# A change to a kernel

A Trainium2 kernel in raw Bass. Each change is traced through the code before it is run; then its result is given, and at the end why.

## The inputs

The reference program's inputs, by name, type and shape:

~~~text
x: float32 [1024, 512]
src: int32 [16384]
dst: int32 [16384]
edge_weight: float32 [16384]
L0_gnn_W: float32 [512, 512]
L0_gnn_bias: float32 [512]
L0_ffn_Wg: float32 [64, 512]
L0_ffn_bg: float32 [64]
L0_ffn_gamma: float32 [64, 512]
L0_ffn_beta: float32 [64, 512]
L0_ffn_W1: float32 [64, 512, 256]
L0_ffn_b1: float32 [64, 256]
L0_ffn_W3: float32 [64, 512, 256]
L0_ffn_b3: float32 [64, 256]
L0_ffn_W2: float32 [64, 256, 512]
L0_ffn_b2: float32 [64, 512]
L0_ffn_gs: float32 [512]
L0_ffn_bs: float32 [512]
L0_ffn_Ws1: float32 [512, 32]
L0_ffn_bs1: float32 [32]
L0_ffn_Ws3: float32 [512, 32]
L0_ffn_bs3: float32 [32]
L0_ffn_Ws2: float32 [32, 512]
L0_ffn_bs2: float32 [512]
~~~

## The kernel

This version passes the check below. Parts that the changes do not touch are left out, as marked.

~~~python
import numpy as np
import concourse.bass as bass
from concourse import mybir
from contextlib import ExitStack
N, D = 1024, 512
EDGES = 16384
EXPERTS, HID, HS = 64, 256, 32
EPS = 1e-5
P = 128
NB = N // P
DC = D // P
HC = HID // P
TILES = EDGES // P
WIN = 16
QUAD = 4
QUADS = TILES // QUAD
# ... lines 17 to 23 stand in the diff
PAIRS = EXPERTS // 2
OVER = 2 * N // CAP
REC = 2
RING = 8
SLOTS = RING // 2 + 2
XG, AHEAD = 4, 4
YS = 4
NOWHERE = 60000.0
def moe_gnn(nc, x, src, dst, ew, W, bias, Wg, bg, gamma, beta, W1, b1, W3, b3, W2, b2,
            gs, bs, Ws1, bs1, Ws3, bs3, Ws2, bs2, out):
# ... lines 34 to 36 left out
    AX = mybir.AxisListType.X
    ds = bass.ds
    ctx = ExitStack()
    with ctx:
# ... lines 41 to 45 left out
        slots = nc.dram_tensor("slots", (EXPERTS * LIST + P, REC), f32).ap()
        totals = nc.dram_tensor("totals", (2 * N, D), f32).ap()
        w13 = sb("w13", [P, RING, 2, DC, HID])
        w2 = sb("w2", [P, RING, HC, D])
        X = sb("X", [P, NB, D])
        A = sb("A", [P, (N + WIN) * 8])
        HW = sb("HW", [P, NB, D])
        GW = sb("GW", [P, DC, D])
        osl = sb("osl", [P, 2, 8, P])
        M = sb("M", [P, 2, QUAD, P])
        xh = sb("xh", [P, 2, D])
        xhT = sb("xhT", [P, 2, DC, P])
        AT = sb("AT", [P, 2, NB, P])
        eT = sb("eT", [P, 3, P])
        wrow = sb("wrow", [1, 2 * TILES + 2 * QUADS])
        neg_base = wrow[:, 0:TILES]
# ... lines 62 to 65 left out
        ident = sb("ident", [P, P])
        ones = sb("ones", [P, P])
        iota = sb("iota", [P, P])
# ... lines 69 to 71 left out
        mv = sb("mv", [P, NB, 2])
        rstd = sb("rstd", [P, NB])
        gT = sb("gT", [P, DC, EXPERTS])
        bT = sb("bT", [P, DC, EXPERTS])
        b13T = sb("b13T", [P, 2, HC, EXPERTS])
        R = sb("R", [P, DC, P])
        bc = sb("bc", [P, P])
        gs4 = sb("gs4", [P, 2, DC])
        small = sb("small", [P, 256])
        raw_wg, raw_g, raw_b = AT[0:64, 0, 0:4, :], AT[0:64, 0, 4:8, :], AT[0:64, 1, 0:4, :]
        raw_b13 = AT[0:64, 1, 4:8, :]
        edge_src, edge_dst = xhT[:, 0, 0, :].bitcast(i32), xhT[:, 0, 1, :].bitcast(i32)
        edge_w = xhT[:, 0, 2, :]
        d8 = xhT[:, 0, 3, :].bitcast(i32)
        shi = xhT[:, 1, 0, :].bitcast(i32)
        slo = xhT[:, 1, 1, :].bitcast(i32)
        key = xhT[:, 1, 2, :]
# ... lines 89 to 95 stand in the diff
        quad_max, sum_row = M[0:1, 1, 0, 0:QUADS], M[0:1, 1, 1, :]
        spread, over_most, reach, general = (M[0:1, 1, 2, i:i + 1] for i in range(4))
        reach_i = M[0:1, 1, 2, 4:5].bitcast(i32)
        biasB = M[:, 0, :, :].rearrange("p a b -> p (a b)")
        stackB = M[0:97, 1, :, :].rearrange("p a b -> p (a b)")
        route_buf = osl[:, :, :, :].rearrange("p a b c -> p (a b c)")
        nx = [route_buf[:, 512:1024], xh[:, 0, :]]
        tmp = route_buf[:, 1024:1536]
        nxT = [xhT[:, i, :, :] for i in range(2)]
# ... lines 105 to 108 left out
        oh = [GW[:, 0, 128 * i:128 * i + 128].rearrange("p (k e) -> p k e", k=2) for i in range(2)]
        Mk = [GW[:, 1, 64 * i:64 * i + 64] for i in range(2)]
        C = GW[:, 1, 128:192]
        picked = GW[:, 1, 192:320].rearrange("p (k e) -> p k e", k=2)
        hsig = GW[:, 1, 320:352]
        slot = GW[:, 1, 352:352 + 2 * NB].bitcast(i32).rearrange("p (s k) -> p s k", k=2)
        weighted = GW[:, 1, 384:448]
        stack = [route_buf[:, 128 * i:128 * i + 97] for i in range(2)]
        before = GW[:, 0, 256:384]
        place = [a.rearrange("p (k n) -> p k n", k=2) for a in (GW[:, 0, 384:512], eT[:, 2, :])]
        value = [a.rearrange("p (k a e) -> p k a e", k=2, a=REC) for a in (
            route_buf[:, 256:512], eT[:, 0:2, :].rearrange("p a t -> p (a t)"))]
        listed = GW[:, 1, 448:512]
        other = route_buf[:, 1856:1920]
        shifted = stats[:, 0:NB * 2 * REC].rearrange("p (s k a) -> p s k a", k=2, a=REC)
        stackT = [GW[0:97, 2 + i // 4, 128 * (i % 4):128 * (i % 4) + 128] for i in range(NB)]
        SLOT_W = 2 * 2 * DC * HID
        SLOT = SLOT_W + 2 * HC * D
        in_A, in_HW, in_AT = A[:, 0:SLOT], HW[:, :, :].rearrange("p b d -> p (b d)"), AT[:, :, :, :].rearrange("p a k n -> p (a k n)")
        up_flat = [w13[:, 2 * v:2 * v + 2, :, :, :].rearrange("p e k c h -> p (e k c h)") for v in range(RING // 2)] + [
            in_A[:, 0:SLOT_W], in_HW]
        down_flat = [w2[:, 2 * v:2 * v + 2, :, :].rearrange("p e m d -> p (e m d)") for v in range(RING // 2)] + [
            in_A[:, SLOT_W:SLOT], in_AT]
        up_w = [a.rearrange("p (e k c h) -> p e k c h", e=2, k=2, c=DC) for a in up_flat]
        down_w = [a.rearrange("p (e m d) -> p e m d", e=2, m=HC) for a in down_flat]
        OS = PAIRS % SLOTS
        xg = [A[:, SLOT + 512 * i:SLOT + 512 * i + 512] for i in range(XG)]
        o = SLOT + 512 * XG
        TOK = A[:, o:o + PAIRS].bitcast(i32)
        DST = A[:, o + PAIRS:o + 2 * PAIRS].bitcast(i32)
        TOKDST = A[:, o:o + 2 * PAIRS].bitcast(i32)
        over_list = A[:, o + 64:o + 66]
        over_idx = A[:, o + 66:o + 68].bitcast(i32)
        ysb = [route_buf[:, 0:512], route_buf[:, 512:1024], GW[:, 2, :], GW[:, 3, :]]
        sl = [route_buf[:, 1024 + 256 * i:1280 + 256 * i].rearrange("p (m t) -> p m t", m=HC) for i in range(2)]
        hT = [route_buf[:, 1536 + 256 * i:1792 + 256 * i].rearrange("p (m t) -> p m t", m=HC) for i in range(2)]
        xe = [xhT[:, i, :, :] for i in range(2)]
        hraw = [xh[:, i, :] for i in range(2)]
# ... lines 147 to 151 left out
        first = tables[0:64, 2:4]
# ... lines 153 to 156 left out
        after = tables[0:64, 48:80]
# ... lines 158 to 178 left out
        bank = [ctx.enter_context(nc.psum_tensor(f"bank{i}", [P, 512], f32)) for i in range(8)]
# ... lines 180 to 182 left out
        edges_in, gw_in, raw_in, small_in, ws_in = (sem(s) for s in (
            "edges_in", "gw_in", "raw_in", "small_in", "ws_in"))
        x_in = [sem(f"x_in{i}") for i in range(4)]
        late_in = sem("late_in")
        consts = sem("consts")
        sentinel_out = sem("sentinel_out")
        dve_chain = sem("dve_chain")
# ... lines 190 to 193 left out
        slo_ready, base_ready, base_ps = sem("slo_ready"), sem("base_ready"), sem("base_ps")
        raw_transposed = sem("raw_transposed")
        raw_evac = sem("raw_evac")
        wsb_ready = sem("wsb_ready")
        sums_done = sem("sums_done")
        stats_ready = sem("stats_ready")
        rstd_ready = sem("rstd_ready")
        xh_ready = sem("xh_ready")
        xhT_ps = sem("xhT_ps")
        xhT_ready = sem("xhT_ready")
        hw_ps = sem("hw_ps")
        hw_ready = sem("hw_ready")
        key_copied, osl_chain, m_pool = sem("key_copied"), sem("osl_chain"), sem("m_pool")
        osl_ready = sem("osl_ready")
        m_ready = sem("m_ready")
        quad_done = [sem("first_quad_done"), sem("second_quad_done")]
        a_chain, zeroed = sem("a_chain"), sem("zeroed")
# ... lines 211 to 245 left out
        def hold(engine):
            engine.sem_inc(held, 1)
        W1v = W1.rearrange("e (p c) h -> p e (c h)", c=DC)
        W3v = W3.rearrange("e (p c) h -> p e (c h)", c=DC)
        W2v = W2.rearrange("e (p m) d -> p e (m d)", m=HC)
        block = ctx.enter_context(nc.Block())
        @block.sync
        def _(sp):
            edge_view = [a.rearrange("(t p) -> t p", p=P) for a in (dst, src, ew)]
            for to, a in zip((edge_dst, edge_src, edge_w), edge_view):
# ... lines 256 to 277 stand in the diff
            def load_up(j, v):
                for k, W13v in enumerate((W1v, W3v)):
                    sp.dma_start(of_kind(up_flat[v], k), W13v[:, 2 * j:2 * j + 2, :]).then_inc(w13_in[v], 16)
# ... lines 281 to 286 stand in the diff
            sp.dma_start(biasB, bias.partition_broadcast(P)).then_inc(late_in, 16)
            sp.dma_start(stackB[0:64, :], b2).then_inc(late_in, 16)
            sp.dma_start(stackB[64:96, :], Ws2).then_inc(late_in, 16)
            sp.dma_start(stackB[96:97, :], bs2.unsqueeze(0)).then_inc(late_in, 16)
            lists = slots[0:EXPERTS * LIST, :].rearrange("(j h n) r -> j h (n r)", h=2, n=LIST)
            for s in range(NB):
                sp.wait_ge(nx_ready, s + 1)
                sp.dma_start(nx_rows[s * P:(s + 1) * P, :], nx[s % 2]).then_inc(nx_out[s % 2], 16)
                if s == NB - 4:
                    sp.wait_ge(at_ps, 2 * NB)
                    load_up(RING // 2, RING // 2)
                    load_down(RING // 2, RING // 2)
                if s == NB - 2:
# ... lines 300 to 302 left out
                    sp.dma_start(L, lists[:, :, 0:CAP * REC]).then_inc(list_in, 16)
                if s == NB - 1:
                    sp.wait_ge(out_ps, NB)
                    load_up(RING // 2 + 1, RING // 2 + 1)
                    load_down(RING // 2 + 1, RING // 2 + 1)
            def load_over(t):
                for h in range(2):
                    at = sp.value_load(over_at[0:1, ds(2 * t + h, 1)], min_val=0, max_val=EXPERTS * CHUNKS)
                    sp.dma_start(over_list[CAP * h:CAP * h + CAP, :], slots[ds(at * CAP, CAP), :]).then_inc(over_in, 16)
            def load_over_up(t):
                for h in range(2):
                    e = sp.value_load(over_expert[0:1, ds(2 * t + h, 1)], min_val=0, max_val=EXPERTS - 1)
                    for k, W13v in enumerate((W1v, W3v)):
                        sp.dma_start(of_kind(up_flat[OS], k)[:, h, :], W13v[:, ds(e, 1), :].rearrange("p a n -> p (a n)")).then_inc(w13_in[OS], 16)
            def load_over_down(t):
                for h in range(2):
                    e = sp.value_load(over_expert[0:1, ds(2 * t + h, 1)], min_val=0, max_val=EXPERTS - 1)
                    sp.dma_start(down_flat[OS].rearrange("p (e n) -> p e n", e=2)[:, h, :],
                                 W2v[:, ds(e, 1), :].rearrange("p a n -> p (a n)")).then_inc(w2_in[OS], 16)
# ... lines 322 to 338 left out
            with sp.If(R2 > 1):
                with sp.Fori(1, R2) as t:
                    sp.wait_ge(y_ps, t + PAIRS)
                    hold(sp)
# ... lines 343 to 348 left out
            hold(sp)
            sp.wait_ge(y_ps, sp.snap(R2 + PAIRS))
            hold(sp)
            for s in range(NB):
                sp.dma_start(back[s], totals.rearrange("(k n) d -> n k d", k=2)[s * P:(s + 1) * P, :, :]).then_inc(back_in[s], 16)
            for s in range(NB):
                sp.wait_ge(x_final, s + 1)
                sp.dma_start(out[s * P:(s + 1) * P, :], X[:, s, :]).then_inc(out_done, 16)
            sp.wait_ge(out_done, 16 * NB)
        @block.gpsimd
        def _(pool):
            g = nc.gpsimd
            g.memset(ones[:, :], 1.0).then_inc(consts, 1)
            pool.wait_ge(consts, 1)
            g.affine_select(out=ident[:, :], in_=ones[:, :], pattern=[[-1, P]], compare_op=ALU.is_equal,
                            fill=0.0, base=0, channel_multiplier=1).then_inc(consts, 1)
            g.iota(iota[:, :], pattern=[[1, P]], base=0, channel_multiplier=0,
                   allow_small_or_imprecise_dtypes=True).then_inc(consts, 1)
# ... lines 367 to 377 stand in the diff
                ins.then_inc(pool_chain, 1)
                pool.wait_ge(pool_chain, pool_n[0])
            def inverse_deviations(blocks, n):
                pool.wait_ge(stats_ready, n)
                c = slice(blocks[0], blocks[-1] + 1)
# ... lines 383 to 388 stand in the diff
                half = (r * (NB // 2) + j) * 4
                for h in range(4):
                    if not first or h >= 2:
                        pool.wait_ge(m_pool, (half + (h - 1)) * 2)
                        hold(pool)
                    g.tensor_copy(key8[h % 2], eT[:, 0, ds(j * 32 + 8 * h, 8)]).then_inc(key_copied, 1)
# ... lines 395 to 419 stand in the diff
                with pool.Fori(1, R1) as r:
                    pool.wait_ge(win_chain, r * 6)
                    hold(pool)
                    with pool.Fori(0, NB // 2) as j:
                        pair(r, j, False)
            def scatter_records(s):
                pool.wait_ge(rec_ready, s + 1)
                if s == 0:
                    pool.wait_ge(sentinel_out, 16)
                    pool.wait_ge(consts, 8)
# ... lines 430 to 433 left out
            link(g.affine_select(out=before, in_=ones[:, :], pattern=[[1, P]], compare_op=ALU.is_gt,
                                 fill=0.0, base=0, channel_multiplier=-1))
            pool.wait_ge(consts, 8)
            link(g.tensor_scalar(shifted, rec, NOWHERE, None, ALU.subtract))
            def deviations(s):
                pool.wait_ge(mv1_ready, s + 1)
                g.tensor_scalar(ve[:, s, 0:1], mv1[:, s, 1:2], 1.0 + EPS, EPS * EPS, ALU.mult, ALU.add)
                link(g.tensor_scalar(ve[:, s, 1:2], mv1[:, s, 1:2], EPS, None, ALU.add))
                link(g.tensor_tensor(rs[:, s, :], ve[:, s, :], mhalf[:, :], ALU.pow))
                g.tensor_scalar(nm[:, s:s + 1], mv1[:, s, 0:1], rs[:, s, 0:1], -1.0, ALU.mult, ALU.mult).then_inc(nm_ready, 1)
                link(g.tensor_tensor(ratio[:, s:s + 1], ve[:, s, 0:1], rs[:, s, 0:1], ALU.mult))
                g.tensor_tensor(ratio[:, s:s + 1], ratio[:, s:s + 1], rs[:, s, 1:2], ALU.mult).then_inc(ratio_ready, 1)
            def values(t):
                i = t % 2
                pool.wait_ge(mk_ready, t + 1)
                g.tensor_tensor(value[i], oh[i].unsqueeze(2).broadcast_to([P, 2, REC, 64]),
                                shifted[:, t, :, :].unsqueeze(3).broadcast_to([P, 2, REC, 64]), ALU.mult).then_inc(value_ready, 1)
            def stacked(t):
# ... lines 452 to 456 left out
                g.tensor_tensor(hsig, vr[:, 64:96], sg, ALU.mult)
                g.tensor_scalar(weighted, oh[i][:, 0, :], share[:, t, 1:2], None, ALU.mult)
                link(g.tensor_scalar(other, oh[i][:, 1, :], share[:, t, 0:1], None, ALU.mult))
                g.tensor_tensor(stack[i][:, 64:96], hsig, vr[:, 96:128], ALU.mult)
# ... lines 461 to 497 left out
            with pool.If(R2 > 1):
                with pool.Fori(1, R2) as t:
                    pool.wait_ge(over_ready, t + 1)
                    hold(pool)
                    gather(over_idx[:, 0:1], 0)
                    pool.wait_ge(y_ready, t + (PAIRS + 1))
                    hold(pool)
                    scatter(over_idx[:, 1:2], 0)
# ... lines 506 to 512 stand in the diff
                for k in range(8):
                    ins = a.activation(osl[:, h % 2, k, :], iota[:, :], ACT.Abs, bias=eT[:, 1, ds(j * 32 + 8 * h + k, 1)])
# ... lines 515 to 554 stand in the diff
                        for h in range(4):
                            one_hots((r * (NB // 2) + j) * 4, j, h, False)
            def copy_a(s):
                if s >= 2:
                    act.wait_ge(out_ps, s - 1)
                for k in range(2):
                    act.wait_ge(at_ps, 2 * s + k + 1)
                    a.copy(AT[:, s % 2, 4 * k:4 * k + 4, :].rearrange("p k n -> p (k n)"),
                           bank[k][:, :]).then_inc(at_ready, 1)
            copy_a(0)
            for s in range(NB + 2):
                if s + 1 < NB:
                    copy_a(s + 1)
                if s >= 2:
                    act.wait_ge(vr_ready, s - 1)
                    a.activation(er[:, 0:64], er[:, 0:64], ACT.Exp, scale=-1.0).then_inc(er_ready, 1)
                    act.wait_ge(vs_ready, s - 1)
                    a.activation(er[:, 64:96], er[:, 64:96], ACT.Exp, scale=-1.0).then_inc(es_ready, 1)
                if 1 <= s <= NB:
# ... lines 574 to 578 left out
                    a.activation(nx[t % 2], X[:, t, :], ACT.Identity, scale=rs[:, t, 0:1], bias=nm[:, t:t + 1]).then_inc(nx_ready, 1)
# ... lines 580 to 582 left out
                    a.copy(nxT[t % 2].rearrange("p c n -> p (c n)"), bank[6][:, :]).then_inc(nxT_ready, 1)
            def hidden(j, b):
                act.wait_ge(h_ps, j + 1)
                a.copy(hraw[b], bank[2 + b][:, :]).then_inc(h_copied, 1)
            def silu(j, b, column):
                act.wait_ge(hT_ps, j + 1)
                for m in range(HC):
                    for h in range(2):
                        ins = a.activation(sl[b][:, m, CAP * h:CAP * h + CAP],
                                           bank[4][:, m * P + CAP * h:m * P + CAP * h + CAP], ACT.Silu,
                                           bias=b13T[:, 0, m, column(h)])
                ins.then_inc(sl_ready, 1)
            def result(j, b, i):
                act.wait_ge(y_ps, j + 1)
                a.copy(ysb[i], bank[6 + b][:, :]).then_inc(y_ready, 1)
            def over_column(t):
                at = [act.value_load(over_expert[0:1, ds(2 * t + h, 1)], min_val=0, max_val=EXPERTS - 1) for h in range(2)]
                return lambda h: ds(at[h], 1)
# ... lines 601 to 618 left out
            with act.If(R2 > 1):
                with act.Fori(1, R2) as t:
# ... lines 621 to 623 left out
                    hold(act)
                    silu(j, 0, column)
                    act.wait_ge(y_out[0], t * 16 + 16 * (PAIRS // YS))
                    hold(act)
                    result(j, 0, 0)
        @block.vector
        def _(dve):
# ... lines 631 to 642 left out
            def mean_and_variance(blocks):
                for b in blocks:
                    if b % 2 == 0:
                        dve.wait_ge(x_in[b // 2], 16)
                    c_st = mark(v.bn_stats(stats[:, 6 * b:6 * b + 6], X[:, b, :]))
                need(c_st)
# ... lines 649 to 654 stand in the diff
            c_lo = mark(v.tensor_scalar(slo, edge_src, P - 1, None, ALU.bitwise_and))
            need(c_d8)
            mark(v.tensor_reduce(mn, d8, AX, ALU.min))
            mark(v.tensor_reduce(mx, d8, AX, ALU.max))
# ... lines 659 to 661 left out
            v.tensor_scalar(slof, slo, -1.0, None, ALU.mult).then_inc(edge_prepped, 1)
            mean_and_variance(range(0, 2))
            dve.wait_ge(edges_transposed, 1)
            by_quad = lambda a: a.rearrange("a (q k) -> a q k", k=QUAD)
            of_quad = lambda a: a.unsqueeze(2).broadcast_to([1, QUADS, QUAD])
# ... lines 667 to 676 stand in the diff
            c_sum = mark(v.tensor_tensor(quad_max, quad_max, quad_min, ALU.subtract))
            need(c_spr)
            c_s = mark(v.tensor_reduce(spread, spread_row, AX, ALU.max))
            need(c_over)
# ... lines 681 to 686 left out
            v.scalar_tensor_tensor(neg_base, over_row, general, mn_row, ALU.mult, ALU.subtract).then_inc(base_ready, 1)
            c_at = mark(v.tensor_scalar(quad_at, quad_min, float(TOP), None, ALU.min))
            c_re = mark(v.tensor_tensor(reach_i, reach, general, ALU.mult))
            need(c_at)
            dve.wait_ge(base_ready, 1)
            c_t = mark(v.scalar_tensor_tensor(by_quad(sum_row), by_quad(neg_base), -1.0, of_quad(quad_at), ALU.mult, ALU.subtract))
# ... lines 693 to 697 left out
            dve.wait_ge(base_ps, 1)
            v.tensor_tensor(eT[:, 0, :], eT[:, 0, :], bank[1][:, 384:512], ALU.add).then_inc(edges_ready, 1)
# ... lines 700 to 702 left out
            def sums(r, j, q, start=False):
                done = dve.snap((r * (NB // 2) + j) * 4)
                at = dve.value_load(quad_at[0:1, ds(j * 8 + q, 1)], min_val=0, max_val=TOP)
                to = A[:, ds(at, QW)]
                dve.wait_ge(quad_done[q % 2], done + (q // 2 + 1))
                dve.wait_ge(a_chain, done * 2 + (q + 4))
# ... lines 709 to 724 stand in the diff
                        dve.wait_ge(raw_evac, 4)
                        for b in range(2, 4):
# ... lines 727 to 747 stand in the diff
            more = dve.snap(R1)
            with dve.If(more > 1):
                with dve.Fori(1, R1) as r:
                    w = dve.snap(r * 6)
                    v.tensor_scalar(eT[:, 0, :], eT[:, 0, :], float(P), None, ALU.subtract).then_inc(win_chain, 1)
                    v.tensor_scalar(neg_base, neg_base, float(TW), None, ALU.subtract).then_inc(win_chain, 1)
# ... lines 754 to 757 left out
                    v.scalar_tensor_tensor(by_quad(sum_row), by_quad(neg_base), -1.0, of_quad(quad_at),
                                           ALU.mult, ALU.subtract).then_inc(win_chain, 1)
                    dve.wait_ge(win_chain, w - 1)
                    v.tensor_scalar(tile_at, sum_row, float(QW - TW), None, ALU.min).then_inc(win_chain, 1)
                    dve.wait_ge(win_chain, w)
                    hold(dve)
                    all_pairs(r, False)
            dve.wait_ge(a_chain, R1 * QUADS + 4)
            dve.wait_ge(hw_ps, NB)
            dve.wait_ge(sums_done, 1)
            link(v.tensor_tensor(bc[:, 64:128], bc[:, 64:128], bank[7][:, 0:64], ALU.add))
            v.memset(C, 0.0).then_inc(edges_ready, 1)
            dve.wait_ge(edges_ready, 2)
            for i in range(2):
                ins = v.memset(stack[i][:, 96:97], 1.0)
            ins.then_inc(edges_ready, 1)
            def relu_add(s):
# ... lines 775 to 778 left out
                v.scalar_tensor_tensor(X[:, s, :], tmp, 0.0, X[:, s, :], ALU.max, ALU.add).then_inc(x1_ready, 1)
                dve.wait_ge(x1_ready, s + 1)
                link(v.bn_stats(st6, X[:, s, :]))
                v.bn_aggr(mv1[:, s, :], st6).then_inc(mv1_ready, 1)
            def route(t):
# ... lines 784 to 786 left out
                link(v.scalar_tensor_tensor(vr[:, 0:64], route_bank[t][:, 0:64], ratio[:, t:t + 1], bc[:, 0:64], ALU.mult, ALU.add))
# ... lines 788 to 793 left out
                link(v.tensor_scalar(gate, er[:, 0:64], 1.0, -2.0 ** -10, ALU.add, ALU.mult))
# ... lines 795 to 802 left out
                link(v.tensor_tensor(oh[i], iota[:, 0:64].unsqueeze(1).broadcast_to([P, 2, 64]),
# ... lines 804 to 806 left out
                v.tensor_scalar(share[:, t, :], m8[:, 0:2], rsum, None, ALU.mult).then_inc(share_ready, 1)
# ... lines 808 to 810 left out
            def rank(t):
                i = t % 2
                dve.wait_ge(rank_ps, t + 1)
                for k in range(2):
                    c_pos = mark(v.tensor_tensor_reduce(out=picked[:, k, :], in0=oh[i][:, k, :], in1=rank_bank[:, P:P + 64],
                                                        scale=1.0, scalar=0.0, op0=ALU.mult, op1=ALU.add,
                                                        accum_out=pos[:, k:k + 1]))
                need(c_pos)
                if t >= DRAM_BLOCKS:
                    v.tensor_tensor(place[i], iota[:, 0:64].unsqueeze(1).broadcast_to([P, 2, 64]),
                                    pos.unsqueeze(2).broadcast_to([P, 2, 64]), ALU.is_equal).then_inc(place_ready, 1)
                v.tensor_tensor(C, C, Mk[i], ALU.add).then_inc(c_ready, 1)
                v.scalar_tensor_tensor(slot[:, t, :], idf[i], float(LIST), pos, ALU.mult, ALU.add).then_inc(rec_ready, 1)
# ... lines 824 to 835 left out
            def add_shared(t):
                dve.wait_ge(z_ps, t + 1)
                v.tensor_tensor(X[:, t, :], X[:, t, :], z_bank[t][:, :], ALU.add).then_inc(z_added, 1)
# ... lines 839 to 860 left out
            def over_table():
# ... lines 862 to 869 left out
                v.scalar_tensor_tensor(chunk, after, expert_at, inside, ALU.add, ALU.mult).then_inc(chunk_ready, 1)
            def over_experts():
# ... lines 872 to 874 left out
                v.tensor_scalar(over_expert[0:1, :], over_expert[0:1, :], float(EXPERTS - 1), None, ALU.min).then_inc(tokens_ready, 1)
# ... lines 876 to 879 left out
            def rows(j, b):
                dve.wait_ge(xe_ps, j + 1)
                tokens = bank[b][:, :].rearrange("p (c h t) -> p c h t", c=DC, h=2)
                to = xe[b].rearrange("p c (h t) -> p c h t", h=2)
                link(v.tensor_tensor(to, tokens, gT[:, :, 2 * j:2 * j + 2].unsqueeze(3).broadcast_to([P, DC, 2, CAP]), ALU.mult))
                v.tensor_tensor(to, to, bT[:, :, 2 * j:2 * j + 2].unsqueeze(3).broadcast_to([P, DC, 2, CAP]), ALU.add).then_inc(xe_ready, 1)
            def over_rows(j, at):
                dve.wait_ge(xe_ps, j + 1)
                hold(dve)
                for h in range(2):
                    for c in range(DC):
                        ins = v.tensor_scalar(xe[0][:, c, CAP * h:CAP * h + CAP], bank[0][:, c * P + CAP * h:c * P + CAP * h + CAP],
                                              gT[:, c, ds(at[h], 1)], bT[:, c, ds(at[h], 1)], ALU.mult, ALU.add)
                ins.then_inc(xe_ready, 1)
            def product(j, b, column):
                dve.wait_ge(sl_ready, j + 1)
                for m in range(HC):
                    for h in range(2):
                        ins = v.scalar_tensor_tensor(hT[b][:, m, CAP * h:CAP * h + CAP],
                                                     bank[4][:, (HC + m) * P + CAP * h:(HC + m) * P + CAP * h + CAP],
                                                     b13T[:, 1, m, column(h)], sl[b][:, m, CAP * h:CAP * h + CAP],
                                                     ALU.add, ALU.mult)
                ins.then_inc(hT_ready, 1)
            def over_at_expert(t):
                return [dve.value_load(over_expert[0:1, ds(2 * t + h, 1)], min_val=0, max_val=EXPERTS - 1) for h in range(2)]
            rows(0, 0)
            for j in range(PAIRS + 1):
# ... lines 907 to 923 left out
                if j == PAIRS:
                    product(j, j % 2, lambda h: ds(at[h], 1))
# ... lines 926 to 928 left out
            with dve.If(R2 > 1):
                with dve.Fori(1, R2) as t:
# ... lines 931 to 935 left out
                    hold(dve)
                    product(j, 0, lambda h: ds(at_t[h], 1))
            for s in range(NB):
                dve.wait_ge(back_in[s], 16)
                link(v.scalar_tensor_tensor(X[:, s, :], back[s][:, 0, :], share[:, s, 1:2], X[:, s, :], ALU.mult, ALU.add))
                v.scalar_tensor_tensor(X[:, s, :], back[s][:, 1, :], share[:, s, 0:1], X[:, s, :], ALU.mult, ALU.add).then_inc(x_final, 1)
        @block.tensor
        def _(pe):
            t = nc.tensor
            pe.wait_ge(consts, 5)
            pe.wait_ge(edge_prepped, 1)
            t.transpose(bank[0][:, 0:P], key, ident[:, :])
            t.transpose(bank[0][:, P:2 * P], slof, ident[:, :])
# ... lines 949 to 956 stand in the diff
                flat = raw.rearrange("e c d -> e (c d)")
                for c in range(DC):
                    ins = t.transpose(bank[2 + i // 2][:, (i % 2) * 256 + 64 * c:(i % 2) * 256 + 64 * c + 64],
                                      flat[:, c:c + DC * (P - 1) + 1:DC], id64)
                if i == 1:
                    ins.then_inc(raw_transposed, 1)
            for i in range(2):
                flat = raw_b13[:, HC * i:HC * i + HC, :].rearrange("e c d -> e (c d)")
                for m in range(HC):
# ... lines 966 to 982 stand in the diff
                        _, at = nc.values_load_multi_w_load_instructions(
                            tile_at[0:1, ds(j * 32 + QUAD * q, QUAD)], engines=[mybir.EngineType.PE],
                            min_val=0, max_val=QW - TW, skip_runtime_bounds_check_because="DVE bounded them by min, and a tile's window starts after its quad's")
                        pe.wait_ge(m_pool, quad + (q + 1))
                        pe.wait_ge(m_ready, quad + (q + 1))
                        pe.wait_ge(zeroed, quad + (q + 1))
                        for k in range(QUAD):
# ... lines 990 to 1003 stand in the diff
                    hold(pe)
                    with pe.Fori(0, NB // 2) as j:
                        pair(r, j, False)
            pe.wait_ge(a_chain, R1 * QUADS + 4)
            hold(pe)
            A3 = A[:, :].rearrange("p (n s) -> p n s", s=8)
            def transpose_a(s):
                if s:
                    pe.wait_ge(at_ready, 2 * s)
                for k in range(NB):
                    ins = t.transpose(bank[k // 4][:, (k % 4) * P:(k % 4 + 1) * P], A3[:, k * P:(k + 1) * P, s], ident[:, :])
                    if k % 4 == 3:
                        ins.then_inc(at_ps, 1)
            def sum_messages(s, ks):
# ... lines 1018 to 1021 left out
                for k in ks:
                    if s == 0 and k == NB - 1:
                        pe.wait_ge(hw_ready, NB)
                    ins = t.matmul(bank[4 + s % 2][:, :], AT[:, s % 2, k, :], HW[:, k, :], start=(k == 0), stop=(k == NB - 1))
                if ks[-1] == NB - 1:
                    ins.then_inc(out_ps, 1)
            def transpose_nx(b):
# ... lines 1029 to 1031 left out
                for c in range(DC):
                    ins = t.transpose(bank[6][:, c * P:(c + 1) * P], nx[b % 2][:, c:c + DC * (P - 1) + 1:DC], ident[:, :])
                ins.then_inc(nxT_ps, 1)
            def route(b):
# ... lines 1036 to 1038 left out
                elif b < NB - 1:
                    pe.wait_ge(vs_ready, b)
                for c in range(DC):
                    ins = t.matmul(route_bank[b][:, 0:P], nxT[b % 2][:, c, :], R[:, c, :], start=(c == 0), stop=(c == DC - 1))
                ins.then_inc(route_ps, 1)
            def rank(b):
# ... lines 1045 to 1050 left out
                t.matmul(rank_bank[:, P:P + 64], ones[:, :], C, start=False, stop=True).then_inc(rank_ps, 1)
# ... lines 1052 to 1062 left out
            def transpose_list():
                pe.wait_ge(list_in, 16)
                for a in range(REC):
                    t.transpose(list_bank[:, 64 + PAIRS * a:64 + PAIRS * a + PAIRS], Lflat[:, a:a + REC * (P - 1) + 1:REC], ident[0:PAIRS, 0:PAIRS])
            def transpose_stack(b):
# ... lines 1068 to 1071 left out
                t.transpose(rank_bank[0:97, 0:P], stack[b % 2], ident[:, :]).then_inc(stack_ps, 1)
# ... lines 1073 to 1082 left out
            pe.wait_ge(wsb_ready, 1)
            pe.wait_ge(hw_ready, NB)
# ... lines 1085 to 1120 left out
            t.matmul(list_bank[0:64, 128:129], C, ones[:, 0:1], start=True, stop=True).then_inc(count_ps, 1)
# ... lines 1122 to 1158 left out
            t.matmul(bank[5][0:64, 1:2], ones[0:64, 0:64], extra, start=True, stop=True).then_inc(first_ps, 1)
            for j in range(PAIRS + 1):
# ... lines 1161 to 1170 left out
                if j == 0:
                    pe.wait_ge(chunk_ready, 1)
                    t.matmul(bank[5][0:1, 2:2 + OVER], ones[0:64, 0:1], chunk, start=True, stop=True).then_inc(chunk_ps, 1)
# ... lines 1174 to 1213 left out
~~~

## The check

Each version is built for the chip and then run in the instruction-level simulator with its race detector on. The run must end, and the outputs must be finite and agree with the reference within bounds. A version can fail by a data race, a semaphore race, a deadlock, NaN or inf, wrong values, a read of memory that it has not written, or a refusal by the build. The simulator fills memory that was never written with NaN and refuses most reads of bytes that still belong to an earlier tile.

## Change 1, to the kernel above

~~~diff
--- before.py
+++ after.py
@@ -17,7 +17,9 @@
 SPAN = 48
 TW, QW = WIN * 8, SPAN * 8
 TOP = (N + WIN) * 8 - QW
-POOL_M = 1
+A_DVE, A_POOL = 2600, 5400
+def pool_tiles(q, first):
+    return 2 if q % 2 and not (first and q < 4) else 1
 CAP = 64
 LIST = N
 CHUNKS = LIST // CAP
@@ -89,7 +91,7 @@
         slof = xhT[:, 1, 3, :]
         Ws = HW[:, NB - 1, 0:4 * 64].rearrange("p (c n) -> p c n", c=DC)
         Wsb = AT[:, 1, 4:6, :].rearrange("p a n -> p (a n)").rearrange("p (c n) -> p c n", c=DC)
-        sentinel = HW[:, 0:5, :].rearrange("p b d -> p (b d)")[:, 0:(EXPERTS * LIST + P) * REC // P]
+        sentinel = w13[:, RING - 2:RING, :, :, :].rearrange("p e k c h -> p (e k c h)")[:, 0:(EXPERTS * LIST + P) * REC // P]
         Mq = [M[:, 0, :, :], M[:, 1, :, :], AT[:, 0, 0:4, :], AT[:, 0, 4:8, :]]
         lohi = M[0:1, 0, 0:2, :]
         over_row, spread_row = M[0:1, 0, 2, :], M[0:1, 0, 3, :]
@@ -256,22 +258,13 @@
                 sp.dma_start(to, a).then_inc(edges_in, 16)
             xv = x.rearrange("(b p) d -> p b d", p=P)
             sp.dma_start(X[:, 0:2, :], xv[:, 0:2, :]).then_inc(x_in[0], 16)
-            v3 = "e (c d) -> e c d"
-            for to, a in ((raw_wg, Wg), (raw_g, gamma), (raw_b, beta)):
-                sp.dma_start(to, a.rearrange(v3, c=4)).then_inc(raw_in, 16)
-            sp.dma_start(raw_b13[:, 0:2, :], b1.rearrange(v3, c=HC)).then_inc(raw_in, 16)
-            sp.dma_start(raw_b13[:, 2:4, :], b3.rearrange(v3, c=HC)).then_inc(raw_in, 16)
-            sp.dma_start(gs4[:, 0, :], gs.rearrange("(p c) -> p c", c=DC)).then_inc(small_in, 16)
-            sp.dma_start(gs4[:, 1, :], bs.rearrange("(p c) -> p c", c=DC)).then_inc(small_in, 16)
+            sp.dma_start(GW[:, :, :], W.rearrange("(p c) n -> p c n", c=DC)).then_inc(gw_in, 16)
+            for i in range(1, 4):
+                sp.dma_start(X[:, 2 * i:2 * i + 2, :], xv[:, 2 * i:2 * i + 2, :]).then_inc(x_in[i], 16)
             sp.dma_start(bc[:, 0:64], bg.partition_broadcast(P)).then_inc(small_in, 16)
             sp.dma_start(bc[:, 64:96], bs1.partition_broadcast(P)).then_inc(small_in, 16)
             sp.dma_start(bc[:, 96:128], bs3.partition_broadcast(P)).then_inc(small_in, 16)
-            sp.dma_start(Ws[:, :, 0:32], Ws1.rearrange("(p c) n -> p c n", c=DC)).then_inc(ws_in, 16)
-            sp.dma_start(Ws[:, :, 32:64], Ws3.rearrange("(p c) n -> p c n", c=DC)).then_inc(ws_in, 16)
-            for i in range(1, 4):
-                sp.dma_start(X[:, 2 * i:2 * i + 2, :], xv[:, 2 * i:2 * i + 2, :]).then_inc(x_in[i], 16)
-            sp.dma_start(GW[:, :, :], W.rearrange("(p c) n -> p c n", c=DC)).then_inc(gw_in, 16)
-            sp.wait_ge(consts, 6)
+            sp.wait_ge(consts, 8)
             sp.dma_start(slots.rearrange("(p n) r -> p (n r)", p=P), sentinel).then_inc(sentinel_out, 16)
             def of_kind(a, k):
                 return a.rearrange("p (e k n) -> p e k n", e=2, k=2)[:, :, k, :]
@@ -281,6 +274,8 @@
             def load_down(j, v):
                 sp.dma_start(down_flat[v].rearrange("p (e n) -> p e n", e=2), W2v[:, 2 * j:2 * j + 2, :]).then_inc(w2_in[v], 16)
             for v in range(RING // 2):
+                if v == RING // 2 - 1:
+                    sp.wait_ge(sentinel_out, 16)
                 load_up(v, v)
                 load_down(v, v)
             sp.wait_ge(edges_ready, 3)
@@ -367,11 +362,12 @@
             g.iota(spare[:, :], pattern=[[1, 1]], base=N, channel_multiplier=1,
                    allow_small_or_imprecise_dtypes=True).then_inc(consts, 1)
             g.memset(mhalf[:, :], -0.5).then_inc(consts, 1)
-            g.memset(sentinel, NOWHERE).then_inc(consts, 1)
             g.iota(rec[:, :, :, 0], pattern=[[P, NB], [0, 2]], base=0, channel_multiplier=1,
                    allow_small_or_imprecise_dtypes=True).then_inc(consts, 1)
             g.iota(rec[:, :, :, 1], pattern=[[P, NB], [N, 2]], base=0, channel_multiplier=1,
                    allow_small_or_imprecise_dtypes=True).then_inc(consts, 1)
+            g.memset(A[:, A_DVE:A_POOL], 0.0).then_inc(a_chain, 1)
+            g.memset(sentinel, NOWHERE).then_inc(consts, 1)
             pool_n = [0]
             def link(ins):
                 pool_n[0] += 1
@@ -383,6 +379,12 @@
                 link(g.tensor_scalar(var_eps[:, c], mv[:, c, 1], EPS, None, ALU.add))
                 g.tensor_tensor(rstd[:, c], var_eps[:, c], mhalf[:, 0:1].broadcast_to([P, len(blocks)]), ALU.pow).then_inc(rstd_ready, 1)
             inverse_deviations(range(0, 2), 1)
+            pool.wait_ge(ws_in, 64)
+            pool.wait_ge(raw_transposed, 2)
+            for c in range(DC):
+                g.tensor_scalar(R[:, c, 64:128], Ws[:, c, :], gs4[:, 0, c:c + 1], None, ALU.mult)
+                ins = g.tensor_scalar(Wsb[:, c, :], Ws[:, c, :], gs4[:, 1, c:c + 1], None, ALU.mult)
+            ins.then_inc(wsb_ready, 1)
             pool.wait_ge(edges_ready, 1)
             R1 = pool.value_load(rounds_sb[0:1, 0:1], min_val=1, max_val=N // WIN)
             def pair(r, j, first):
@@ -395,25 +397,19 @@
                     g.tensor_copy(w8[h % 2], eT[:, 2, ds(j * 32 + 8 * h, 8)]).then_inc(key_copied, 1)
                     pool.wait_ge(key_copied, (half + (h + 1)) * 2)
                     for q in (2 * h, 2 * h + 1):
+                        if first and q in (5, 7):
+                            b = q - 3
+                            inverse_deviations(range(b, b + 2), b // 2 + 1)
                         if not first or q >= 4:
                             pool.wait_ge(quad_done[q % 2], half + (q // 2 - 1))
-                        elif q == 2:
-                            pool.wait_ge(raw_transposed, 2)
-                        hold(pool)
-                        for k in range(POOL_M):
+                            hold(pool)
+                        for k in range(pool_tiles(q, first)):
                             t = (q % 2) * QUAD + k
                             ins = g.tensor_scalar(Mq[q % 4][:, k, :], iota[:, :], key8[h % 2][:, t:t + 1], w8[h % 2][:, t:t + 1],
                                                   ALU.is_equal, ALU.mult)
                         ins.then_inc(m_pool, 1)
             pair(0, 0, True)
-            inverse_deviations(range(2, NB), 2)
-            pool.wait_ge(small_in, 80)
-            pool.wait_ge(ws_in, 32)
-            pool.wait_ge(raw_transposed, 2)
-            for c in range(DC):
-                g.tensor_scalar(R[:, c, 64:128], Ws[:, c, :], gs4[:, 0, c:c + 1], None, ALU.mult)
-                ins = g.tensor_scalar(Wsb[:, c, :], Ws[:, c, :], gs4[:, 1, c:c + 1], None, ALU.mult)
-            ins.then_inc(wsb_ready, 1)
+            inverse_deviations(range(6, NB), 4)
             with pool.Fori(1, NB // 2) as j:
                 pair(0, j, False)
             with pool.If(R1 > 1):
@@ -506,7 +502,16 @@
         @block.scalar
         def _(act):
             a = nc.scalar
-            a.memzero(A[:, :]).then_inc(a_chain, 4)
+            v3 = "e (c d) -> e c d"
+            for to, of in ((raw_wg, Wg), (raw_g, gamma), (raw_b, beta)):
+                act.dma_start(to, of.rearrange(v3, c=4)).then_inc(raw_in, 16)
+            act.dma_start(raw_b13[:, 0:2, :], b1.rearrange(v3, c=HC)).then_inc(raw_in, 16)
+            act.dma_start(raw_b13[:, 2:4, :], b3.rearrange(v3, c=HC)).then_inc(raw_in, 16)
+            act.dma_start(Ws[:, :, 0:32], Ws1.rearrange("(p c) n -> p c n", c=DC)).then_inc(ws_in, 16)
+            act.dma_start(Ws[:, :, 32:64], Ws3.rearrange("(p c) n -> p c n", c=DC)).then_inc(ws_in, 16)
+            act.dma_start(gs4[:, 0, :], gs.rearrange("(p c) -> p c", c=DC)).then_inc(ws_in, 16)
+            act.dma_start(gs4[:, 1, :], bs.rearrange("(p c) -> p c", c=DC)).then_inc(ws_in, 16)
+            a.memzero(A[:, A_POOL:]).then_inc(a_chain, 1)
             def one_hots(half, j, h, first):
                 if not first or h >= 2:
                     act.wait_ge(quad_done[1], half + (h - 1))
@@ -515,40 +520,39 @@
                 ins.then_inc(osl_chain, 1)
                 act.wait_ge(osl_chain, half + (h + 1))
                 a.activation(osl[:, h % 2, :, :], osl[:, h % 2, :, :], ACT.Relu, scale=-1.0, bias=1.0).then_inc(osl_ready, 1)
-            def x_transposed(g, u):
-                act.wait_ge(xhT_ps, g + 1)
-                a.copy(xhT[:, u, :, :].rearrange("p c n -> p (c n)"), bank[4 + u][:, :]).then_inc(xhT_ready, 1)
             def x_times_w(g, u):
                 act.wait_ge(hw_ps, g + 1)
-                act.wait_ge(sentinel_out, 16)
                 a.copy(HW[:, ds(g, 1), :].rearrange("p a n -> p (a n)"), bank[6 + u][:, :]).then_inc(hw_ready, 1)
-            def pair(j, last):
+            def pair(j, first, last):
                 half = j * 4
-                x_transposed(j * 2, 0)
-                one_hots(half, j, 2, False)
-                one_hots(half, j, 3, False)
-                x_times_w(j * 2, 0)
-                x_transposed(j * 2 + 1, 1)
+                for u in range(2):
+                    if u:
+                        one_hots(half, j, 2, False)
+                    one_hots(half, j, 2 * u + 1, first)
+                    x_times_w(j * 2 + u, u)
                 if not last:
                     one_hots(half + 4, j + 1, 0, False)
-                    one_hots(half + 4, j + 1, 1, False)
-                    x_times_w(j * 2 + 1, 1)
             act.wait_ge(slo_ready, 1)
-            one_hots(0, 0, 0, True)
+            for k in range(8):
+                ins = a.activation(osl[:, 0, k, :], iota[:, :], ACT.Abs, bias=eT[:, 1, k:k + 1])
+            ins.then_inc(osl_chain, 1)
+            act.wait_ge(xhT_ps, 1)
+            a.copy(xhT[:, 0, :, :].rearrange("p c n -> p (c n)"), bank[4][:, :]).then_inc(xhT_ready, 1)
+            act.wait_ge(osl_chain, 1)
+            a.activation(osl[:, 0, :, :], osl[:, 0, :, :], ACT.Relu, scale=-1.0, bias=1.0).then_inc(osl_ready, 1)
             act.wait_ge(raw_transposed, 1)
             a.copy(R[:, :, 0:64], bank[2][:, 0:256].rearrange("p (c e) -> p c e", c=DC)).then_inc(raw_evac, 1)
             a.copy(gT[:, :, :].rearrange("p c e -> p (c e)"), bank[2][:, 256:512]).then_inc(raw_evac, 1)
             act.wait_ge(raw_transposed, 2)
             a.copy(bT[:, :, :].rearrange("p c e -> p (c e)"), bank[3][:, 0:256]).then_inc(raw_evac, 1)
             a.copy(b13T[:, :, :, :].rearrange("p a m e -> p (a m e)"), bank[3][:, 256:512]).then_inc(raw_evac, 1)
-            one_hots(0, 0, 1, True)
             act.wait_ge(edges_ready, 1)
             R1 = act.value_load(rounds_sb[0:1, 0:1], min_val=1, max_val=N // WIN)
-            with act.Fori(0, NB // 2 - 1) as j:
-                pair(j, False)
-            pair(NB // 2 - 1, True)
             act.wait_ge(wsb_ready, 1)
-            x_times_w(NB - 1, 1)
+            pair(0, True, False)
+            with act.Fori(1, NB // 2 - 1) as j:
+                pair(j, False, False)
+            pair(NB // 2 - 1, False, True)
             with act.If(R1 > 1):
                 with act.Fori(1, R1) as r:
                     with act.Fori(0, NB // 2) as j:
@@ -649,6 +653,7 @@
                 for b in blocks:
                     ins = v.bn_aggr(mv[:, b, :], stats[:, 6 * b:6 * b + 6])
                 ins.then_inc(stats_ready, 1)
+            v.memset(A[:, 0:A_DVE], 0.0).then_inc(a_chain, 2)
             dve.wait_ge(edges_in, 48)
             c_d8 = mark(v.tensor_scalar(d8, edge_dst, 3, None, ALU.arith_shift_left))
             c_hi = mark(v.tensor_scalar(shi, edge_src, 7, None, ALU.arith_shift_right))
@@ -667,10 +672,15 @@
             mn_row, mx_row = lohi[:, 0, :], lohi[:, 1, :]
             c_row = mark(v.tensor_copy(lohi.rearrange("a b t -> a (b t)"), bank[1][0:1, 0:2 * P]))
             v.tensor_copy(eT[:, :, :].rearrange("p a t -> p (a t)"), bank[0][:, 0:3 * P]).then_inc(slo_ready, 1)
+            def standard_rows(b, u):
+                v.tensor_scalar(xh[:, u, :], X[:, ds(b, 1), :].rearrange("p a n -> p (a n)"),
+                                mv[:, ds(b, 1), 0], rstd[:, ds(b, 1)], ALU.subtract, ALU.mult).then_inc(xh_ready, 1)
             need(c_row)
             c_min = mark(v.tensor_reduce(quad_min, by_quad(mn_row), AX, ALU.min))
             c_max = mark(v.tensor_reduce(quad_max, by_quad(mx_row), AX, ALU.max))
             c_spr = mark(v.tensor_tensor(spread_row, mx_row, mn_row, ALU.subtract))
+            dve.wait_ge(rstd_ready, 1)
+            standard_rows(0, 0)
             need(c_min)
             c_over = mark(v.tensor_tensor(by_quad(over_row), by_quad(mn_row), of_quad(quad_min), ALU.subtract))
             need(c_max)
@@ -709,16 +719,17 @@
                 if not start:
                     v.memset(bank[(q - 1) % 4][:, 0:QW], 0.0).then_inc(zeroed, 1)
                 v.tensor_tensor(to, to, bank[q % 4][:, 0:QW], ALU.add).then_inc(a_chain, 1)
-            def sum_pair(r, j, with_x, first):
+            def transposed_rows(b, u):
+                dve.wait_ge(xhT_ps, b + 1)
+                if not isinstance(b, int) or b > 1:
+                    dve.wait_ge(hw_ps, b - 1)
+                v.tensor_copy(xhT[:, u, :, :].rearrange("p c n -> p (c n)"), bank[4 + u][:, :]).then_inc(xhT_ready, 1)
+            def sum_pair(r, j, with_x, first, last=False):
                 for q in range(8):
-                    if with_x and q < 2:
-                        b = j * 2 + q
-                        if first or q == 0:
-                            dve.wait_ge(rstd_ready, 1 if first else 2)
-                        v.tensor_scalar(xh[:, q, :], X[:, ds(b, 1), :].rearrange("p a n -> p (a n)"),
-                                        mv[:, ds(b, 1), 0], rstd[:, ds(b, 1)],
-                                        ALU.subtract, ALU.mult).then_inc(xh_ready, 1)
+                    u = q // 4
+                    b = j * 2 + u
                     if with_x and first and q == 0:
+                        standard_rows(1, 1)
                         for b in range(2):
                             v.memset(bank[b][:, 0:QW], 0.0).then_inc(zeroed, 1)
                     if with_x and first and q == 2:
@@ -727,21 +738,32 @@
                             v.memset(bank[b][:, 0:QW], 0.0).then_inc(zeroed, 1)
                     if first and q == 2:
                         dve.wait_ge(raw_transposed, 2)
-                    for k in range(POOL_M, QUAD):
+                    for k in range(pool_tiles(q, with_x and first), QUAD):
                         t = j * 32 + (QUAD * q + k)
                         ins = v.tensor_scalar(Mq[q % 4][:, k, :], iota[:, :], eT[:, 0, ds(t, 1)], eT[:, 2, ds(t, 1)],
                                               ALU.is_equal, ALU.mult)
                     ins.then_inc(m_ready, 1)
-                    if with_x and first and q == 1:
-                        mean_and_variance(range(2, NB))
                     if q >= BEHIND:
                         sums(r, j, q - BEHIND, with_x and first and q == BEHIND)
                     elif not first:
                         sums(r, j - 1, q - BEHIND + 8)
+                    if with_x and q % 4 == 3 and not (last and u):
+                        transposed_rows(b + 1, 1 - u)
+                    if with_x and first and q in (3, 4, 6):
+                        c = {3: 2, 4: 4, 6: 6}[q]
+                        mean_and_variance(range(c, c + 2))
+                    if with_x and first and q in (5, 6):
+                        dve.wait_ge(rstd_ready, 2)
+                        standard_rows(q - 3, q - 5)
+                    if with_x and not first and not last and q % 4 == 1:
+                        dve.wait_ge(rstd_ready, 4)
+                        dve.wait_ge(xhT_ps, b + 1)
+                        standard_rows(b + 2, u)
             def all_pairs(r, with_x):
                 sum_pair(r, 0, with_x, True)
-                with dve.Fori(1, NB // 2) as j:
+                with dve.Fori(1, NB // 2 - 1) as j:
                     sum_pair(r, j, with_x, False)
+                sum_pair(r, NB // 2 - 1, with_x, False, True)
                 for q in range(8 - BEHIND, 8):
                     sums(r, NB // 2 - 1, q)
             all_pairs(0, True)
@@ -949,8 +971,6 @@
             t.transpose(bank[0][:, 2 * P:3 * P], edge_w, ident[:, :])
             t.matmul(bank[1][0:1, 0:P], mn, ident[:, :], start=True, stop=True)
             t.matmul(bank[1][0:1, P:2 * P], mx, ident[:, :], start=True, stop=True).then_inc(edges_transposed, 1)
-            pe.wait_ge(base_ready, 1)
-            t.matmul(bank[1][:, 384:512], ones[0:1, :], neg_base, start=True, stop=True).then_inc(base_ps, 1)
             pe.wait_ge(raw_in, 80)
             id64 = ident[0:64, 0:64]
             for i, raw in enumerate((raw_wg, raw_g, raw_b)):
@@ -966,17 +986,34 @@
                     c = HC * i + m
                     ins = t.transpose(bank[3][:, 256 + 64 * c:320 + 64 * c], flat[:, m:m + HC * (P - 1) + 1:HC], id64)
             ins.then_inc(raw_transposed, 1)
+            def x_rows(g, u):
+                pe.wait_ge(xh_ready, g + 1)
+                for c in range(DC):
+                    ins = t.transpose(bank[4 + u][:, c * P:(c + 1) * P], xh[:, u, c:c + DC * (P - 1) + 1:DC], ident[:, :])
+                ins.then_inc(xhT_ps, 1)
+            def x_product(g, u):
+                pe.wait_ge(gw_in, 16)
+                pe.wait_ge(xhT_ready, g + 1)
+                if not isinstance(g, int) or g > 1:
+                    pe.wait_ge(hw_ready, g - 1)
+                for c in range(DC):
+                    ins = t.matmul(bank[6 + u][:, :], xhT[:, u, c, :], GW[:, c, :], start=(c == 0), stop=(c == DC - 1))
+                ins.then_inc(hw_ps, 1)
+            x_rows(0, 0)
+            pe.wait_ge(base_ready, 1)
+            t.matmul(bank[1][:, 384:512], ones[0:1, :], neg_base, start=True, stop=True).then_inc(base_ps, 1)
+            x_product(0, 0)
+            x_rows(1, 1)
             pe.wait_ge(edges_ready, 1)
             R1 = pe.value_load(rounds_sb[0:1, 0:1], min_val=1, max_val=N // WIN)
-            def pair(r, j, with_x):
+            def pair(r, j, with_x, first=False, last=False):
                 half = pe.snap((r * (NB // 2) + j) * 4)
                 quad = pe.snap(half * 2)
                 for u in range(2):
-                    if with_x:
-                        pe.wait_ge(xh_ready, j * 2 + u + 1)
-                        for c in range(DC):
-                            ins = t.transpose(bank[4 + u][:, c * P:(c + 1) * P], xh[:, u, c:c + DC * (P - 1) + 1:DC], ident[:, :])
-                        ins.then_inc(xhT_ps, 1)
+                    if with_x and not (first and u == 0):
+                        x_product(j * 2 + u, u)
+                        if not (last and u):
+                            x_rows(j * 2 + u + 1, 1 - u)
                     for q in range(4 * u, 4 * u + 4):
                         if q % 2 == 0:
                             pe.wait_ge(osl_ready, half + (q // 2 + 1))
@@ -990,14 +1027,10 @@
                             ins = t.matmul(bank[q % 4][:, ds(at[k], TW)], osl[:, (q // 2) % 2, (q % 2) * QUAD + k, :],
                                            Mq[q % 4][:, k, :], start=False, stop=(k == QUAD - 1), skip_group_check=True)
                         ins.then_inc(quad_done[q % 2], 1)
-                    if with_x:
-                        pe.wait_ge(gw_in, 16)
-                        pe.wait_ge(xhT_ready, j * 2 + u + 1)
-                        for c in range(DC):
-                            ins = t.matmul(bank[6 + u][:, :], xhT[:, u, c, :], GW[:, c, :], start=(c == 0), stop=(c == DC - 1))
-                        ins.then_inc(hw_ps, 1)
-            with pe.Fori(0, NB // 2) as j:
+            pair(0, 0, True, first=True)
+            with pe.Fori(1, NB // 2 - 1) as j:
                 pair(0, j, True)
+            pair(0, NB // 2 - 1, True, last=True)
             with pe.If(R1 > 1):
                 with pe.Fori(1, R1) as r:
                     pe.wait_ge(win_chain, r * 6)
~~~

### Trace

1. Hunks in order.
 - Constants: `A_DVE, A_POOL` and `pool_tiles` replace `POOL_M`.
 - `sentinel` moves from `HW` to `w13` slots 6 and 7.
 - SP: the raw, `gs4` and Ws loads leave; `GW` and X move up; three `bc` loads remain on `small_in`; the `consts` wait becomes 8. `load_up(3, 3)` waits on `sentinel_out`.
 - Pool: a memset of part of `A`, `sentinel` last, Wsb work moved ahead of `edges_ready`, deviations split in four.
 - ACT: takes the raw, Ws and gs4 loads, zeroes the tail of `A`, keeps one xhT copy.
 - DVE: zeroes the head of `A`, gains `standard_rows` and `transposed_rows`.
 - PE: `x_rows`, `x_product`, peeled pairs.

2. `consts` after the change: ones 1, ident 2, iota 3, spare 4, mhalf 5, rec 6 and 7, sentinel 8. SP's `wait_ge(consts, 8)` covers the memset. The sentinel takes (65536+128)*2/128 = 1026 words; `w13[:, 6:8]` has 2*2*4*256 = 4096. Only `load_up(3, 3)` writes those slots in the early loads, and `sp.wait_ge(sentinel_out, 16)` precedes it. The space and the order hold.

3. Zeroing `A`: columns 0:2600 by DVE (+2), 2600:5400 by Pool (+1), 5400:8320 by ACT (+1). `sums` with q=0 waits `a_chain` for 0+4, and DVE adds nothing more before that wait, so only all three memsets can meet it. Later waits are s+4, and PE's is R1*32+4. The totals agree.

4. Wsb: Pool waits `ws_in` 64, and ACT issues exactly four DMAs on it (Ws1, Ws3, gs, bs). `Wsb` overlies `raw_b13`, and `raw_transposed` 2 releases it. ACT's write of `HW` block 7, where `Ws` lies, follows `act.wait_ge(wsb_ready, 1)`. Pool's q=2 write into `Mq[2]`, over `raw_wg`, follows the same earlier raw wait. These close.

5. Startup cycle? DVE's `standard_rows(0, 0)` needs `rstd_ready` 1; Pool gives it after `stats_ready` 1, before its raw wait. PE runs the raw transposes, then `x_rows(0, 0)`, then waits `base_ready`, which DVE gives after `standard_rows`. ACT copies bank 4 after `slo_ready` and `xhT_ps` 1. No cycle.

6. `xhT_ready` has two incrementers, ACT for block 0 and DVE afterwards. Can DVE meet the wait for 1? `transposed_rows(1, 1)` waits `xhT_ps` 2, from `x_rows(1, 1)`, which PE issues after `x_product(0, 0)` has passed its wait on 1. ACT's increment is therefore the only one that can meet it.

7. Buffers of the x path.
 - Block 2 goes into `xhT[:, 0]` after `hw_ps` 1, when product 0 has finished reading.
 - Block 2 in `xh[:, 0]` is written at q=5, after DVE saw `xhT_ps` 2 at q=3; block 3 at q=6 likewise.
 - Middle trip j=1: q=1 waits `xhT_ps` 3 and writes block 4; q=5 waits 4 and writes block 5. j=2 writes 6 and 7; the last trip writes none.
 - `x_product(2)` waits `hw_ready` 1 before bank 6 is reused. `x_rows(2, 0)` into bank 4 follows PE's wait on `xhT_ready` 2.
 - The last transposed block is 7, at j=3 q=3; q=7 is skipped by `last`. PE mirrors that.

8. Deviations: `stats_ready` rises to 2, 3, 4 after DVE q=3, 4, 6. Pool waits 2 at q=5, 3 at q=7, and 4 after the pair. DVE's q=5 needs `rstd_ready` 2, which Pool gives before its own q=5 quad wait. Pool's q=4 needs quad 0 only. PE reaches quads 0 to 3 before it needs `xh_ready` 3. `BEHIND` is not printed; a `BEHIND` of 2 or 3 fits `Mq` reuse and this order, and its value is not guessed.

9. Pool's second tile on odd q is k=1. At q=5 it writes `M[:, 1, 1, :]`, the home of `sum_row`. In round 0 `sum_row` was consumed before `edges_ready`. In later rounds Pool waits `win_chain` r*6 first. It closes. DVE starts its k at the same `pool_tiles` value: `with_x and first` agrees with Pool's `first` at j=0, round 0.

10. Removed waits. The old Pool block held `pool.wait_ge(small_in, 80)`, `ws_in` 32 and `raw_transposed` 2. The last two have successors. `small_in` 80 counted gs4's two and `bc`'s three DMAs. gs4 now counts on `ws_in`; the three `bc` loads still increment `small_in`, to 48, and no printed line of the new version waits on it.

11. Is `bc` ordered some other way? Formerly: `small_in` 80, then `wsb_ready`, then PE's `pe.wait_ge(wsb_ready, 1)`, then `sums_done`, then DVE's `dve.wait_ge(sums_done, 1)` and `link(v.tensor_tensor(bc[:, 64:128], bc[:, 64:128], bank[7][:, 0:64], ALU.add))`. Now `wsb_ready` depends on `ws_in` and `raw_transposed`, with no tie to `bc`. The DVE waits before the add are `a_chain`, `hw_ps` and `sums_done`; none counts the `bc` DMAs.

12. Could later SP DMAs cover it? The sentinel DMA is issued after them on the same queue and is waited on. The Trainium skill's page "DMA: Bandwidth & Descriptors" says that completion is not FIFO per issuing engine, and that the ordering an author has is the DMA's own completion semaphore. X and `GW` are even issued before `bc`. So the DMA write of `bc[:, 64:128]` and DVE's read and write of it have nothing between them. The route's read of `bc[:, 0:64]` has no wait on `small_in` before it either.

13. An unprinted wait on `small_in`? Unchanged text would have been written for a total of 80; a wait above 48 would now hang. No printed line shows either, so the verdict rests on the missing order.

14. Weighing: the space, the zeroing counts, the x pipeline and the sentinel close. The dropped `small_in` wait leaves the `bc` loads unordered with DVE's in-place add. In time the load would most likely land long before, so values would look right, but a race detector judges order. The forecast is a data race on `bc`; a hang through an unseen wait for 80 is the lesser alternative.

Verdict before the run: it fails with a data race (chance of passing: 13 in 100).

### Result

The version failed with a data race.

~~~text
RaceCondition: Single-core race (core 0)
READ(bc) without proper synchronization with prior op WRITE(bc) that updates small_in to 32, but this READ only waited on small_in >= 0. The prior op is SDMA packets on HWDGE queue of SP (qSPDynamicHW) engines 0,1,2,3,4,5,6,7,8,9,10,11,12,13,14,15 (#9 on engine 0).
Prior Instruction I-61 :  SP DMACopy out=[dt.float32@bc_set+64:[[128, 128], [1, 32]]] in=[dt.float32@in_L0_ffn_bs1_dram_set:[[0, 128], [1, 32]]] queue=qSPDynamicHW mode=Copy oob_is_err=True cce_op=AluOpType.bypass single_packet=False ant_dge_precooked=True  update:S[small_in]+=16
Current Instruction I-4583 : DVE TensorTensor wait:S[sums_done]>=1 out=[dt.float32@bc_set+64:[[128, 128], [1, 64]]] in=[dt.float32@bc_set+64:[[128, 128], [1, 64]], dt.float32@bank7_set:[[512, 128], [1, 64]]] op=AluOpType.add  update:S[dve_chain]++1
~~~

## Trying a fix

Steps 10 to 12 found this fault. I-61 is the bs1 load, which brings small_in to 32; I-4583 is DVE's in-place add on bc[:, 64:128], waiting only on sums_done. DVE needs small_in at 48, all three bc loads, before that add and route's later read.

~~~diff
--- before.py
+++ after.py
@@ -788,4 +788,5 @@
             dve.wait_ge(hw_ps, NB)
             dve.wait_ge(sums_done, 1)
+            dve.wait_ge(small_in, 48)
             link(v.tensor_tensor(bc[:, 64:128], bc[:, 64:128], bank[7][:, 0:64], ALU.add))
             v.memset(C, 0.0).then_inc(edges_ready, 1)
~~~

Three bc loads of 16 each make 48, and no other printed DMA counts on small_in, so the wait is exact and can be met: SP issues them before any wait that depends on DVE's later work. Route reads bc[:, 0:64] on DVE after the same wait. The risks are a left-out increment or reader of bc, and a later fault hidden by this race, since the change moved many waits. Chance of passing: 83 in 100.

The patched version passed the check.

The pass confirms that the wait on `small_in` for 48 closes the race and that the check finds no second fault behind it; the patched version was not run on a chip. The patch cures the fault and undoes no line of the change. DVE's add now waits for all three `bc` loads, though it touches only the two in `bc[:, 64:128]`; the third is needed by DVE's later reads, so little order is added.

## Why change 1 failed

The rule is in the Trainium skill's page "DMA: Bandwidth & Descriptors": the ordering to rely on is the DMA's own full semaphore count, and placing DMAs on the same queue is not a substitute. Before the change Pool's wait for 80 gave that order, and `wsb_ready` and `sums_done` carried it to DVE.

A chip has the same gap: a late load would spoil the biases, or overwrite the sum. With so much work in between, the loads have likely landed by then; not run.

The trace in hindsight. The forecast was right, and by the real cause. Steps 10 to 12 decided it, and they hold. Step 13 left open an unprinted wait on `small_in`; the message's "small_in >= 0" settles that none orders this read, and the hang held as the lesser alternative did not come first. Step 8 rested on the unprinted `BEHIND`, and step 11 on the left-out PE lines behind `sums_done`; the patched version, which differs by one wait, bears out that neither hid a fault the check sees. The message reports only the add; the read of `bc[:, 0:64]` that step 12 named was not reported, and the same wait covers that read.

To carry over. When loads move to another semaphore and a combined wait is deleted, list every load that the old wait counted and find, for each one, moved or left behind, a wait that covers its full count, directly or through a chain, before the first later access of its bytes, including accesses on other engines that were covered only through a chain.
